# A change to a kernel

A Trainium2 kernel in raw Bass. Each change is traced through the code before it is run; then its result is given, and at the end why.

## The inputs

From the reference program:

~~~python
kernel_name = 'mk_decoder_preln_d1_seqx_r4_0b03f2'
~~~

The reference program's inputs, by name, type and shape:

~~~text
x: float32 [4, 512, 512]
fside_BxS2xS2_0: float32 [4, 512, 512]
ctx_1024: float32 [4, 512, 256]
L0_attn_Wq: float32 [2, 512, 512]
L0_attn_Wk: float32 [2, 512, 512]
L0_attn_Wv: float32 [2, 512, 512]
L0_attn_Wg: float32 [2, 512, 512]
L0_attn_Wo: float32 [2, 512, 512]
L0_attn_gn_gamma: float32 [2, 512]
L0_attn_gn_beta: float32 [2, 512]
L0_attn_W1: float32 [2, 512, 2048]
L0_attn_b1: float32 [2, 2048]
L0_attn_W2: float32 [2, 2048, 512]
L0_attn_b2: float32 [2, 512]
L0_attn_ln_gamma: float32 [512]
L0_attn_ln_beta: float32 [512]
L0_ffn_router_weight: float32 [8, 512]
L0_ffn_sh_gate: float32 [2048, 512]
L0_ffn_sh_up: float32 [2048, 512]
L0_ffn_sh_down: float32 [512, 2048]
L0_ffn_r_gate: float32 [256, 512]
L0_ffn_r_up: float32 [256, 512]
L0_ffn_r_down: float32 [512, 256]
~~~

## The kernel

This version passes the check below. Parts that the changes do not touch are left out, as marked.

~~~python
import concourse.bass as bass
from concourse import mybir
from contextlib import ExitStack
P = 128
BATCH, SEQ, DIM = 4, 512, 512
LAYERS, HEADS, FF = 2, 8, 2048
HEAD = DIM // HEADS
KT = DIM // P
TT = SEQ // P
CHUNKS = 4
FT = FF // CHUNKS // P
INTER, MOE = 2048, 256
# ... lines 13 to 16 left out
EXPERTS = 8
EPS = 1e-5
QEPS = 1e-6
QMAX = 127.0
MAGIC = 1.5 * 2 ** 23
SHARED = INTER // GW
MASK_AT = [0, 512, 896, 1152]
SCOLS = 1280
GROUPS = [(0, 0, 512), (512, 1, 384), (896, 2, 384)]
I_DVE = ["stats", "aggr", "vareps", "xn"]
LN_DVE = ["stats", "aggr", "vareps", "xn", "lo0", "lo1", "lo2", "lo3"]
# ... lines 28 to 37 stand in the diff
AT_POOL = ["gate"]
F_PE = ["h0", "h1", "h2", "h3"]
F_ACT = ["h0", "h1", "h2", "h3"]
F_DVE = ["lo0", "lo1", "lo2", "lo3"]
F_POOL = ["hi0", "hi1", "hi2", "hi3"]
FT_PE = ["o0", "o1", "o2", "o3"]
FT_DVE = ["o0", "o1", "o2", "o3"]
QK = {1: KT, 2: QI // P}
# ... lines 46 to 58 left out
G_ACT = ["g0", "g1"]
G_DVE = ["p0", "p1", "lo0", "lo1"]
# ... lines 61 to 64 left out
def at(item, steps, name):
    return item * len(steps) + (steps.index(name) + 1)
def decoder_kernel(nc, x, wa_attn, wb_attn, wa_ffn, wb_ffn, params, b2, consts, decay,
# ... lines 68 to 72 left out
    with ExitStack() as ctx:
# ... lines 74 to 77 left out
        X = sb("resid", [P, BATCH * TT, DIM], f32)
        XT = sb("xT", [P, 2, BATCH, KT, SEQ], f32r)
# ... lines 80 to 83 left out
        OP = sb("operands", [P, 8192], f32r)
        WK = sb("work", [P, 3584], f32)
        xn = sb("x_norm", [P, TT, DIM], f32)
        xtmp = sb("x_affine", [P, 2, SEQ], f32)
        ident = sb("ident", [P, P], f32)
        causal = sb("causal", [P, P], f32)
# ... lines 90 to 93 left out
        dec = sb("decay", [P, CHUNKS, 2, TT, 2], f32)
        half = sb("minus_half", [P, 8], f32)
        one = sb("one", [P, 1], f32)
# ... lines 97 to 99 left out
        rstd = sb("rstd", [P, TT], f32)
        ysum = sb("y_sum", [P, 8], f32)
        ymean = sb("y_mean", [P, 8], f32)
        yssq = sb("y_sumsq", [P, 8], f32)
        yvar = sb("y_var", [P, 8], f32)
        yrs = sb("y_rstd", [P, 8], f32)
        bank = [ctx.enter_context(nc.psum_tensor(f"bank{i}", [P, 512], f32)) for i in range(8)]
        ones = sb("ones", [P, P], f32)
        identb = sb("ident_bf16", [P, P], bf16)
        Rraw = sb("router_raw", [P, KT, EXPERTS], f32)
        R = sb("router", [P, 2, KT, EXPERTS], f32r)
# ... lines 111 to 116 left out
        w_rows = {1: rawA[:, :].rearrange("p (t n) -> p t n", t=4),
                  2: WK[:, 0:1024].rearrange("p (t n) -> p t n", t=4)}
        hrows = rawB[:, :].rearrange("p (t n) -> p t n", t=4)
        xT_q = WK[:, 1024:2048].bitcast(bf16).rearrange("p (k n) -> p k n", k=KT)
        wT_q = WK[:, 2048:3072].bitcast(bf16).rearrange("p (k n) -> p k n", k=KT)
        row = WK[:, 3072:3584]
        diag = xtmp[:, :, :].rearrange("p a (k n) -> p a k n", k=KT)
        qrow = xtmp[:, :, :].rearrange("p a n -> p (a n)").bitcast(bf16).rearrange("p (t n) -> p t n", t=4)
        G = OP[:, 0:4096].rearrange("p (i s f n) -> p i s f n", i=2, s=2, f=2)
        wg = WA[:, :, :].rearrange("p s (r k n) -> p s r k n", r=2, k=KT)
# ... lines 127 to 133 stand in the diff
        H = OP[:, :].rearrange("p (i s f n) -> p i s f n", i=2, s=2, f=FT)
        w1 = WA[:, :, :].rearrange("p s (k n) -> p s k n", k=KT)
        w2 = WB[:, :, :].rearrange("p s (k n) -> p s k n", k=FT)
        vraw = WK[:, 0:512]
# ... lines 138 to 143 stand in the diff
        lng, lnb = prm[:, 0:4], prm[:, 4:8]
        gn = prm[:, 8:24].rearrange("p (a c) -> p a c", a=2)
        b1 = prm[:, 24:56].rearrange("p (c f) -> p c f", f=FT)
        loaded = sem("consts_loaded")
        halves = sem("minus_half_set")
# ... lines 149 to 157 left out
        a_pe, a_act, a_dve, a_pool = sem("attn_pe"), sem("attn_act"), sem("attn_dve"), sem("attn_pool")
        at_pe, at_act, at_dve, at_pool = (sem("attn_out_pe"), sem("attn_out_act"),
# ... lines 160 to 168 left out
        def f(ap):
            return ap.bitcast(f32)
        def split_product(pe, out_, w, v, start, stop):
            (wh, wl), (vh, vl) = w, v
            pe.matmul(out_, wh, vh, start=start, stop=False)
            pe.matmul(out_, wh, vl, start=False, stop=False)
            return pe.matmul(out_, wl, vh, start=False, stop=stop)
        def hl(ap, *i):
            return ap[(slice(None), 0, *i)], ap[(slice(None), 1, *i)]
# ... lines 178 to 181 left out
        NITEM = CHUNKS * BATCH
        @block.sync
        def _(sp):
# ... lines 185 to 205 left out
            def load_quant(b):
                sp.dma_start(rawB[:, :].rearrange("p (t n) -> p t n", t=TT),
                             x[bass.ds(b * SEQ, SEQ), :].rearrange("(t p) n -> p t n", p=P)).then_inc(x0_in, 16)
                sp.dma_start(rawA[:, :], q_w[bass.ds(b, 1), :, :].rearrange("o p n -> p (o n)")).then_inc(q_in, 16)
                sp.dma_start(WK[:, 0:1024], q_ctx[bass.ds(b, 1), :, :].rearrange("o p n -> p (o n)")).then_inc(qc_in, 16)
# ... lines 211 to 223 left out
        def _(pe):
            pe.wait_ge(loaded, LOADS)
            pe.wait_ge(halves, 5)
            def ln_transpose(n, free):
                pe.wait_ge(ln_dve, at(n, LN_DVE, "xn"))
                for k in range(KT):
                    if k < 2:
                        if free:
                            free(k)
                    else:
                        pe.wait_ge(ln_act, at(n, LN_ACT, f"x{k - 2}"))
                    for t in range(TT):
                        mm = pe.transpose(bank[k % 2][:, t * P:(t + 1) * P], xn[:, t, k * P:(k + 1) * P], ident[:, :])
                    mm.then_inc(ln_pe, 1)
            def xt_ready(n):
# ... lines 239 to 313 stand in the diff
                        pe.wait_ge(at_dve, at(i - 1, AT_DVE, f"o{t + 2}"))
                    split_product(pe, bank[6 + t % 2][:, :],
                                  (gated[:, 0, t * P:(t + 1) * P], gated[:, 1, t * P:(t + 1) * P]),
                                  (WB[:, 0, 0:DIM], WB[:, 1, 0:DIM]), True, True).then_inc(at_pe, 1)
            def attn_chunk(base, gc, ln0):
                chunk0 = ln0 is not None
                pe.wait_ge(wa_hi, gc + 1)
                pe.wait_ge(wa_lo, gc + 2)
                for b in range(BATCH):
                    i = base + b
# ... lines 324 to 336 stand in the diff
            def ffn_head(b, i, chunk0, ln0, first):
                for ft in range(FT):
                    if not first:
                        pe.wait_ge(f_act, at(i - 1, F_ACT, f"h{ft}"))
                    for k in range(KT):
                        mm = split_product(pe, bank[ft][:, :], hl(w1, k, slice(ft * P, (ft + 1) * P)), hl(XT, b, k),
                                           k == 0, k == KT - 1)
                    mm.then_inc(f_pe, 1)
                if chunk0 and b + 1 < BATCH:
                    ln_transpose(ln0 + b + 1, lambda k: pe.wait_ge(f_act, at(i, F_ACT, f"h{k}")))
            def ffn_out(b, i, first):
                pe.wait_ge(f_dve, at(i, F_DVE, "lo3"))
                pe.wait_ge(f_pool, at(i, F_POOL, "hi3"))
                for t in range(TT):
                    if t >= 2:
                        pe.wait_ge(ft_dve, at(i, FT_DVE, f"o{t - 2}"))
                    elif not first:
                        pe.wait_ge(ft_dve, at(i - 1, FT_DVE, f"o{t + 2}"))
                    for k in range(FT):
                        mm = split_product(pe, bank[6 + t % 2][:, :], hl(H[:, b % 2], k, slice(t * P, (t + 1) * P)),
                                           hl(w2, k), k == 0, k == FT - 1)
                    mm.then_inc(ft_pe, 1)
            def ffn_chunk(base, gc, ln0):
# ... lines 360 to 362 left out
                for b in range(BATCH):
                    i = base + b
                    first = chunk0 and b == 0
                    if chunk0:
                        xt_ready(ln0 + b)
                    ffn_head(b, i, chunk0, ln0, first)
                    if not first:
# ... lines 370 to 373 left out
            with pe.Fori(0, LAYERS) as layer:
                base, gc, ln0 = layer * NITEM, layer * 2 * CHUNKS, layer * 2 * BATCH
                ln_transpose(ln0, None)
                attn_chunk(base, gc, ln0)
# ... lines 378 to 384 stand in the diff
                with pe.Fori(1, CHUNKS) as c:
                    ffn_chunk(base + c * BATCH, gc + CHUNKS + c, None)
                ffn_out(BATCH - 1, base + NITEM - 1, False)
            def quant_stage(b, s):
                K = QK[s]
                W = w_rows[s]
# ... lines 391 to 394 left out
                for k in range(K):
                    if k >= 2:
                        pe.wait_ge(q_dve, at(b, Q_DVE, f"x{k - 2}_{s}"))
                    for t in range(TT):
                        mm = pe.transpose(bank[k % 2][:, t * P:(t + 1) * P], xrows[:, t, k * P:(k + 1) * P], ident[:, :])
                    mm.then_inc(q_pe, 1)
                pe.wait_ge([q_in, qc_in][s - 1], 16 * (b + 1))
                for k in range(K):
                    if k >= 2:
                        pe.wait_ge(q_dve, at(b, Q_DVE, f"w{k - 2}_{s}"))
                    for t in range(TT):
                        mm = pe.transpose(bank[6 + k % 2][:, t * P:(t + 1) * P], W[:, t, k * P:(k + 1) * P], ident[:, :])
                    mm.then_inc(q_pe, 1)
                pe.wait_ge(q_dve, at(b, Q_DVE, f"diag_{s}"))
                for a in range(2):
                    for k in range(K):
                        mm = pe.matmul(bank[2 + a][:, k * P:(k + 1) * P], ones[:, :], diag[:, a, k, :], start=True, stop=True)
                    mm.then_inc(q_pe, 1)
                pe.wait_ge(q_act, at(b, Q_ACT, f"xq_{s}"))
                for k in range(K):
                    for t in range(TT):
                        mm = pe.transpose(bank[k].bitcast(bf16)[:, t * P:(t + 1) * P] if k < 2 else
# ... lines 417 to 420 left out
                for k in range(4):
                    mm = pe.matmul(bank[2][:, k * P:(k + 1) * P], ones[:, :], diag[:, 0, k, :], start=True, stop=True)
                mm.then_inc(q_pe, 1)
                pe.wait_ge(q_act, at(b, Q_ACT, f"wq_{s}"))
                for k in range(K):
                    for t in range(4):
                        mm = pe.transpose([bank[6], bank[7], bank[3], bank[0]][k].bitcast(bf16)[:, t * P:(t + 1) * P],
# ... lines 428 to 430 left out
                for t in range(TT):
                    if t >= 2:
                        pe.wait_ge(q_dve, at(b, Q_DVE, f"o{t - 2}_{s}"))
                    for k in range(K):
                        mm = pe.matmul(bank[4 + t % 2][:, :], xT_q[:, k, t * P:(t + 1) * P], wT_q[:, k, :],
# ... lines 436 to 440 left out
            def mlp_head(b, i, chunk0, first):
                for n, (role, ft) in enumerate([(0, 0), (1, 0), (0, 1), (1, 1)]):
                    if not first:
                        sem_, steps, name = (g_act, G_ACT, f"g{ft}") if role == 0 else (g_dve, G_DVE, f"p{ft}")
                        pe.wait_ge(sem_, at(i - 1, steps, name))
                    for k in range(KT):
                        mm = split_product(pe, bank[n][:, :], hl(wg, role, k, slice(ft * P, (ft + 1) * P)), hl(XT, b, k),
# ... lines 448 to 450 left out
                    def free(k):
                        if k == 0:
                            pe.wait_ge(g_act, at(i, G_ACT, "g0"))
                        else:
                            pe.wait_ge(g_dve, at(i, G_DVE, "p0"))
                    ln_transpose(LN_LAST + b + 1, free)
            def mlp_out(b, i, first):
                pe.wait_ge(g_dve, at(i, G_DVE, "lo1"))
                for t in range(TT):
# ... lines 460 to 463 left out
                    for k in range(2):
                        mm = split_product(pe, bank[6 + t % 2][:, :], hl(G[:, b % 2], k, slice(t * P, (t + 1) * P)),
                                           hl(wd, k), k == 0, k == 1)
                    mm.then_inc(gt_pe, 1)
            def mlp_chunk(base, gc, chunk0):
                pe.wait_ge(wa_hi, gc + 1)
                pe.wait_ge(wa_lo, gc + 2)
                for b in range(BATCH):
                    i = base + b
                    first = chunk0 and b == 0
# ... lines 474 to 487 left out
            pe.wait_ge(r_dve, 1 + R_DVE.index("weights"))
            for bt in range(BATCH * TT):
                b, t = divmod(bt, TT)
                for k in range(KT):
                    (xh, xl) = hl(XT, b, k, slice(t * P, (t + 1) * P))
                    mm = split_product(pe, bank[4][:, bt * EXPERTS:(bt + 1) * EXPERTS], (xh, xl), hl(R, k), k == 0, k == KT - 1)
            mm.then_inc(r_pe, 1)
# ... lines 495 to 497 left out
        def _(act):
            act.wait_ge(loaded, LOADS)
            def split_in(gc, last_use):
                act.wait_ge(rawA_in, 16 * (gc + 1))
                last_use()
                act.activation(WA[:, 0, :], rawA[:, :], ACT.Copy).then_inc(wa_hi, 1)
            def split_out(gc, cols, last_use):
                act.wait_ge(rawB_in, 16 * (gc + 1))
                last_use()
                act.activation(WB[:, 0, 0:cols], rawB[:, 0:cols], ACT.Copy).then_inc(wb_hi, 1)
            def ln_affine(n):
                for k in range(KT):
# ... lines 510 to 514 left out
                                   scale=lng[:, k:k + 1], bias=lnb[:, k:k + 1]).then_inc(ln_act, 1)
            def attn_chunk(base, gc, ln0, lc):
                chunk0 = ln0 is not None
                split_in(gc, lambda: None if chunk0 else act.wait_ge(a_pe, at(base - 1, A_PE, "g")))
# ... lines 519 to 548 stand in the diff
                act.wait_ge(gn_col, lc + 1)
                act.wait_ge(at_pe, at(i, AT_PE, "t"))
                act.activation(gt, bank[4][:, :], ACT.Identity, scale=gncol[:, 0:1],
                               bias=gncol[:, 1:2]).then_inc(at_act, 1)
            def attn_tail_hi(i):
                act.wait_ge(at_pool, at(i, AT_POOL, "gate"))
                act.activation(gated[:, 0, :], gt, ACT.Copy).then_inc(at_act, 1)
            def ffn_chunk(base, gc, ln0, lc):
# ... lines 557 to 562 left out
                act.activation(b1col[:, :], b1[:, bass.ds(lc, 1), :].rearrange("p o f -> p (o f)"), ACT.Copy).then_inc(b1_col, 1)
                act.wait_ge(b1_col, lc + 1)
                for b in range(BATCH):
                    i = base + b
                    first = chunk0 and b == 0
# ... lines 568 to 590 left out
            def quant_stage(b, s):
                K = QK[s]
                D = K * P
                W = w_rows[s]
# ... lines 595 to 599 left out
                for k in range(K):
                    act.wait_ge(q_pe, at(b, Q_PE, f"xq{k}_{s}"))
                    src = (bank[k] if k < 2 else bank[4 + k % 2]).bitcast(bf16)[:, 0:SEQ]
                    ins = act.activation(xT_q[:, k, :], src, ACT.Copy)
# ... lines 604 to 650 left out
        def _(dve):
# ... lines 652 to 659 left out
            def split_in(gc):
                dve.wait_ge(wa_hi, gc + 1)
                dve.tensor_tensor(WA[:, 1, :], rawA[:, :], f(WA[:, 0, :]), ALU.subtract).then_inc(wa_lo, 1)
            def split_out(gc, cols):
                dve.wait_ge(wb_hi, gc + 1)
                dve.tensor_tensor(WB[:, 1, 0:cols], rawB[:, 0:cols], f(WB[:, 0, 0:cols]), ALU.subtract).then_inc(wb_lo, 1)
            def ln_stats(n, b):
                for t in range(TT):
                    ins = dve.bn_stats(stats[:, t, :], X[:, b * TT + t, :])
                ins.then_inc(ln_dve, 1)
                dve.wait_ge(ln_dve, at(n, LN_DVE, "stats"))
                dve.memset(ve[:, :], 0.0)
                for t in range(TT):
                    ins = dve.bn_aggr(mv[:, t, :], stats[:, t, :])
                ins.then_inc(ln_dve, 1)
                dve.wait_ge(ln_dve, at(n, LN_DVE, "aggr"))
                dve.tensor_scalar(ve[:, :], mv[:, :, 1], EPS, None, ALU.add).then_inc(ln_dve, 1)
                dve.wait_ge(ln_pool, at(n, LN_POOL, "rstd"))
                for t in range(TT):
                    ins = dve.tensor_scalar(xn[:, t, :], X[:, b * TT + t, :], mv[:, t, 0:1], rstd[:, t:t + 1],
                                            ALU.subtract, ALU.mult)
                ins.then_inc(ln_dve, 1)
            def ln_low(n, b):
                for k in range(KT):
                    dve.wait_ge(ln_pool, at(n, LN_POOL, f"hi{k}"))
                    dve.tensor_tensor(XT[:, 1, b, k, :], xtmp[:, k % 2, :], f(XT[:, 0, b, k, :]), ALU.subtract).then_inc(ln_dve, 1)
            def low(dst, full, hi):
                return dve.tensor_tensor(dst, full, f(hi), ALU.subtract)
            def attn_chunk(base, gc, ln0, c):
                chunk0 = ln0 is not None
                split_in(gc)
                for b in range(BATCH):
# ... lines 692 to 726 stand in the diff
                dve.tensor_scalar(ymean[:, :], ysum[:, :], 1.0 / HEAD, None, ALU.mult).then_inc(a_dve, 1)
                dve.wait_ge(a_dve, at(i, A_DVE, "ymean"))
                dve.tensor_tensor(y8, y8, ymean[:, :].unsqueeze(2).to_broadcast([P, 8, HEAD]), ALU.subtract).then_inc(a_dve, 1)
# ... lines 730 to 743 stand in the diff
                chunk0 = ln0 is not None
                split_in(gc)
                for b in range(BATCH):
                    i = base + b
                    first = chunk0 and b == 0
                    for ft in range(FT):
                        dve.wait_ge(f_pool, at(i, F_POOL, f"hi{ft}"))
                        low(H[:, b % 2, 1, ft, :], hid[:, ft, :], H[:, b % 2, 0, ft, :]).then_inc(f_dve, 1)
                    if chunk0 and b + 1 < BATCH:
                        ln_stats(ln0 + b + 1, b + 1)
                        add_b2(layer, b + 1, ln0 + b + 1)
                        ln_low(ln0 + b + 1, b + 1)
                    if not first:
# ... lines 757 to 759 left out
            def ffn_tail(i, b):
                for t in range(TT):
                    dve.wait_ge(ft_pe, at(i, FT_PE, f"o{t}"))
                    dve.tensor_tensor(X[:, b * TT + t, :], X[:, b * TT + t, :], bank[6 + t % 2][:, :], ALU.add).then_inc(ft_dve, 1)
            def add_b2(layer, b, n):
                dve.wait_ge(b2_in, 16 * (layer + 1))
                dve.wait_ge(ln_dve, at(n, LN_DVE, "xn"))
                dve.tensor_tensor(X[:, b * TT:(b + 1) * TT, :], X[:, b * TT:(b + 1) * TT, :],
                                  b2row[:, :].unsqueeze(1).to_broadcast([P, TT, DIM]), ALU.add).then_inc(b2_added, 1)
            for b in range(BATCH):
                dve.wait_ge(x_in[b], 16)
                for t in range(TT):
                    ins = dve.bn_stats(stats[:, t, :], X[:, b * TT + t, :])
                ins.then_inc(i_dve, 1)
                dve.wait_ge(i_dve, at(b, I_DVE, "stats"))
                for t in range(TT):
                    ins = dve.bn_aggr(mv[:, t, :], stats[:, t, :])
                ins.then_inc(i_dve, 1)
                dve.wait_ge(i_dve, at(b, I_DVE, "aggr"))
                dve.tensor_scalar(ve[:, :], mv[:, :, 1], EPS, None, ALU.add).then_inc(i_dve, 1)
                dve.wait_ge(i_pool, b + 1)
                for t in range(TT):
                    Xt = X[:, b * TT + t, :]
                    ins = dve.tensor_scalar(Xt, Xt, mv[:, t, 0:1], rstd[:, t:t + 1], ALU.subtract, ALU.mult)
                ins.then_inc(i_dve, 1)
            dve.wait_ge(i_dve, BATCH * len(I_DVE))
            with dve.Fori(0, LAYERS) as layer:
                base, gc, ln0 = layer * NITEM, layer * 2 * CHUNKS, layer * 2 * BATCH
                ln_stats(ln0, 0)
                ln_low(ln0, 0)
                attn_chunk(base, gc, ln0, 0)
# ... lines 791 to 797 stand in the diff
                ln_low(ln0 + BATCH, 0)
                ffn_chunk(base, gc + CHUNKS, ln0 + BATCH, layer)
                with dve.Fori(1, CHUNKS) as c:
                    ffn_chunk(base + c * BATCH, gc + CHUNKS + c, None, layer)
                ffn_tail(base + NITEM - 1, BATCH - 1)
            AX_, AW, WI, RA, S_, RS, XM, XS, XR, WM, WS, WR = range(12)
            def quant_stage(b, s):
                K = QK[s]
                D = K * P
                W = w_rows[s]
# ... lines 808 to 823 left out
                dve.tensor_tensor(qs[:, RA, 0:K], qs[:, AX_, 0:K], qs[:, WI, 0:K], ALU.mult).then_inc(q_dve, 1)
# ... lines 825 to 829 left out
                for a, r in enumerate((S_, RS)):
                    for k in range(K):
                        ins = dve.tensor_scalar(diag[:, a, k, :], ident[:, :], qs[:, r, k:k + 1], None, ALU.mult)
                ins.then_inc(q_dve, 1)
                def rounded(V, recip, mul):
                    for t in range(4):
                        ins = dve.tensor_scalar(V[:, t, 0:D], V[:, t, 0:D], qs[:, recip, t:t + 1], -QMAX, ALU.mult, ALU.max)
# ... lines 837 to 857 left out
                for k in range(4):
                    ins = dve.tensor_scalar(diag[:, 0, k, :], ident[:, :], qs[:, WS, k:k + 1], None, ALU.mult)
# ... lines 860 to 912 left out
            def mlp_tail(i, b, routed):
                for t in range(TT):
# ... lines 915 to 919 left out
                    else:
                        dve.tensor_tensor(Xt, Xt, bank[6 + t % 2][:, :], ALU.add).then_inc(gt_dve, 1)
            dve.wait_ge(r_hi, 1)
            dve.tensor_tensor(R[:, 1, :, :], Rraw[:, :, :], f(R[:, 0, :, :]), ALU.subtract).then_inc(r_dve, 1)
# ... lines 924 to 931 left out
            dve.wait_ge(r_dve, 1 + R_DVE.index("logits"))
            for t in range(BATCH * TT):
                ins = dve.max(top[:, t, :], lg[:, t, :])
            ins.then_inc(r_dve, 1)
            dve.wait_ge(r_dve, 1 + R_DVE.index("top"))
            dve.tensor_tensor(rt[:, 0, :], top[:, :, 1], top[:, :, 0], ALU.subtract).then_inc(r_dve, 1)
            dve.wait_ge(r_act, 1)
            dve.tensor_scalar(rt[:, 2, :], rt[:, 1, :], 1.0, None, ALU.add).then_inc(r_dve, 1)
            dve.wait_ge(r_dve, 1 + R_DVE.index("den"))
            dve.reciprocal(rt[:, 3, :], rt[:, 2, :]).then_inc(r_dve, 1)
            dve.wait_ge(r_dve, 1 + R_DVE.index("rden"))
            dve.tensor_tensor(rt[:, 4, :], rt[:, 1, :], rt[:, 3, :], ALU.mult).then_inc(r_dve, 1)
            dve.wait_ge(r_dve, 1 + R_DVE.index("w2"))
            dve.tensor_tensor(rt[:, 5, :], rt[:, 3, :], rt[:, 4, :], ALU.add).then_inc(r_dve, 1)
            dve.wait_ge(r_dve, 1 + R_DVE.index("comb"))
            mlp_chunk(SHARED * BATCH, ADEPTH + SHARED, False, routed=True)
            mlp_tail(GITEM - 1, BATCH - 1, True)
        @block.gpsimd
        def _(pool):
            pool.wait_ge(loaded, LOADS)
# ... lines 952 to 958 stand in the diff
                for k in range(KT):
                    pool.wait_ge(ln_act, at(n, LN_ACT, f"x{k}"))
                    round_high(XT[:, 0, b, k, :], xtmp[:, k % 2, :]).then_inc(ln_pool, 1)
            def gate(i, b):
                pool.wait_ge(at_act, at(i, AT_ACT, "t"))
                pool.tensor_tensor(gt, gt, sg[:, b % 2, :], ALU.mult).then_inc(at_pool, 1)
            def attn_chunk(base, ln0):
                chunk0 = ln0 is not None
                for b in range(BATCH):
                    i = base + b
                    if chunk0 and b + 1 < BATCH:
                        ln_high(ln0 + b + 1, b + 1)
# ... lines 971 to 990 stand in the diff
                    pool.tensor_tensor(yrs[:, :], yvar[:, :], half[:, :], ALU.pow).then_inc(a_pool, 1)
            def ffn_chunk(base, ln0):
                chunk0 = ln0 is not None
                for b in range(BATCH):
                    i = base + b
                    for ft in range(FT):
# ... lines 997 to 999 left out
                        round_high(H[:, b % 2, 0, ft, :], hid[:, ft, :]).then_inc(f_pool, 1)
                    if chunk0 and b + 1 < BATCH:
                        ln_high(ln0 + b + 1, b + 1)
            for b in range(BATCH):
                pool.wait_ge(i_dve, at(b, I_DVE, "vareps"))
                pool.tensor_tensor(rstd[:, :], ve[:, :], half[:, 0:TT], ALU.pow).then_inc(i_pool, 1)
            with pool.Fori(0, LAYERS) as layer:
                base, ln0 = layer * NITEM, layer * 2 * BATCH
                ln_high(ln0, 0)
# ... lines 1009 to 1016 left out
            def quant_stage(b, s):
# ... lines 1018 to 1021 left out
                W = w_rows[s]
# ... lines 1023 to 1028 left out
            def mlp_chunk(base, chunk0):
                for b in range(BATCH):
                    i = base + b
                    for ft in range(2):
# ... lines 1033 to 1035 left out
                        round_high(G[:, b % 2, 0, ft, :], hid[:, ft, :]).then_inc(g_pool, 1)
# ... lines 1037 to 1043 left out
def kernel(**inputs):
# ... lines 1045 to 1057 left out
    arrays = {
        "x_rows": I["x"].reshape(BATCH * SEQ, DIM),
        "wa_attn": np.concatenate([np.stack([column_blocks(I["L0_attn_W" + r][l], P) for r in "qkvg"], 2)
                                   .reshape(CHUNKS, P, -1) for l in L]),
        "wb_attn": np.concatenate([row_blocks(I["L0_attn_Wo"][l], P) for l in L]),
        "wa_ffn": np.concatenate([column_blocks(I["L0_attn_W1"][l], FF // CHUNKS) for l in L]),
        "wb_ffn": np.concatenate([row_blocks(I["L0_attn_W2"][l], FF // CHUNKS) for l in L]),
        "param_columns": np.concatenate([columns(I["L0_attn_" + n]) for n in
                                         ("ln_gamma", "ln_beta", "gn_gamma", "gn_beta", "b1")], 1),
        "b2": I["L0_attn_b2"],
# ... lines 1068 to 1074 stand in the diff
    arrays["quant_w"] = np.stack([row_blocks(w, QO)[0] for w in I["fside_BxS2xS2_0"]])
    arrays["quant_ctx"] = np.stack([row_blocks(w, DIM)[0] for w in I["ctx_1024"]])
    gate, up = (np.concatenate([column_blocks(I["L0_ffn_" + p + n].T, GW) for p in ("sh_", "r_")]) for n in ("gate", "up"))
    arrays["wa_mlp"] = np.concatenate([gate, up], 2)
    arrays["wb_mlp"] = np.concatenate([row_blocks(I["L0_ffn_" + p + "down"].T, GW) for p in ("sh_", "r_")])
    arrays["router_w"] = column_blocks(I["L0_ffn_router_weight"].T, EXPERTS)[0]
    nc = bacc.Bacc("TRN2", target_bir_lowering=False, num_devices=1)
    arrays = {k + "_dram": np.ascontiguousarray(v) for k, v in arrays.items()}
    args = [nc.dram_tensor(k, v.shape, mybir.dt.from_np(v.dtype), kind="ExternalInput").ap() for k, v in arrays.items()]
    out = nc.dram_tensor("out_dram", (BATCH * SEQ, DIM), mybir.dt.float32, kind="ExternalOutput").ap()
    decoder_kernel(nc, *args, out)
    r = run(nc, [arrays], core_ids=[0])
    return r.results[0]["out_dram"].reshape(BATCH, SEQ, DIM)
~~~

## The check

Each version is built for the chip and then run in the instruction-level simulator with its race detector on. The run must end, and the outputs must be finite and agree with the reference within bounds. A version can fail by a data race, a semaphore race, a deadlock, NaN or inf, wrong values, a read of memory that it has not written, or a refusal by the build. The simulator fills memory that was never written with NaN and refuses most reads of bytes that still belong to an earlier tile.

## Change 1, to the kernel above

~~~diff
--- before.py
+++ after.py
@@ -28,10 +28,11 @@
 LN_POOL = ["rstd", "hi0", "hi1", "hi2", "hi3"]
 LN_PE = ["t0", "t1", "t2", "t3"]
 LN_ACT = ["x0", "x1", "x2", "x3"]
-A_PE = ["v", "q", "k", "g", "vt", "s0", "s1", "s2", "s3", "s4", "s5", "y"]
-A_ACT = ["v", "q", "k", "g", "s0", "s1", "s2", "s3", "s4", "s5"]
-A_DVE = ["q", "k", "v", "s0", "s1", "s2", "s3", "s4", "s5", "y", "ysum", "ymean", "yc", "ysq", "yvar", "yn"]
-A_POOL = ["vhi", "vlo", "s0", "s1", "s2", "s3", "s4", "s5", "ysq", "rstd"]
+A_PE = ["q", "k", "v", "s0", "s1", "g", "vt", "s2", "s3", "s4", "s5", "y"]
+A_ACT = ["q", "k", "v", "s0", "s1", "g", "s2", "s3", "s4", "s5", "y"]
+A_DVE = ["q", "k", "m0", "m1", "s0", "s1", "v", "m2", "m3", "s2", "s3", "m4", "m5", "s4", "s5",
+         "y", "ysum", "ymean", "yc", "ysq", "yvar", "yn"]
+A_POOL = ["vhi", "vlo", "ysq", "rstd"]
 AT_PE = ["t", "o0", "o1", "o2", "o3"]
 AT_ACT = ["t", "hi"]
 AT_DVE = ["lo", "o0", "o1", "o2", "o3"]
@@ -127,7 +128,7 @@
         wd = WB[:, :, 0:1024].rearrange("p s (k n) -> p s k n", k=2)
         qT = OP[:, 0:1024].rearrange("p (s n) -> p s n", s=2)
         kT = OP[:, 1024:2048].rearrange("p (s n) -> p s n", s=2)
-        vH = OP[:, 2048:3072].rearrange("p (s t n) -> p s t n", s=2, t=TT)
+        vH = OP[:, 2048:3072].rearrange("p (t r s n) -> p t r s n", t=TT, r=2, s=2)
         S = OP[:, 3072:3072 + 4 * SCOLS].rearrange("p (r s n) -> p r s n", r=2, s=2)
         gated = WB[:, :, 1536:2048]
         wq4 = WA[:, :, :].rearrange("p s (r k n) -> p s r k n", r=4, k=KT)
@@ -138,6 +139,7 @@
         vdec = WK[:, 512:1024]
         sg = WK[:, 1024:2048].rearrange("p (i n) -> p i n", i=2)
         y = WK[:, 2048:2560]
+        ylow = WK[:, 2560:3072].rearrange("p (t r n) -> p t r n", t=TT, r=2)
         ysq = WK[:, 2560:3072]
         gt = WK[:, 3072:3584]
         hid = WK[:, 0:2048].rearrange("p (f n) -> p f n", f=FT)
@@ -239,75 +241,46 @@
                 pe.wait_ge(ln_dve, at(n, LN_DVE, "lo3"))
                 pe.wait_ge(ln_pool, at(n, LN_POOL, "hi3"))
                 pe.wait_ge(ln_act, at(n, LN_ACT, "x3"))
-            def attn_head(b, i, chunk0, ln0, first):
-                for n, role in enumerate(["v", "q", "k", "g"]):
-                    if n < 2 and not first:
-                        pe.wait_ge(a_act, at(i - 1, A_ACT, ["k", "g"][n]))
-                        if n == 0:
-                            pe.wait_ge(a_dve, at(i - 1, A_DVE, "k"))
-                    if n == 2:
-                        pe.wait_ge(a_act, at(i, A_ACT, "v"))
-                    if n == 3:
-                        pe.wait_ge(a_dve, at(i, A_DVE, "q"))
-                    w = ["q", "k", "v", "g"].index(role)
-                    for k in range(KT):
-                        mm = split_product(pe, bank[n % 2][:, :], hl(wq4, w, k), hl(XT, b, k), k == 0, k == KT - 1)
-                    mm.then_inc(a_pe, 1)
-                if chunk0 and b + 1 < BATCH:
-                    def free(k):
-                        if k == 0:
-                            pe.wait_ge(a_act, at(i, A_ACT, "k"))
-                            pe.wait_ge(a_dve, at(i, A_DVE, "k"))
-                        else:
-                            pe.wait_ge(a_act, at(i, A_ACT, "g"))
-                    ln_transpose(ln0 + b + 1, free)
-            def attn_rest(i, first):
-                pe.wait_ge(a_act, at(i, A_ACT, "v"))
-                if not first:
-                    pe.wait_ge(at_act, at(i - 1, AT_ACT, "t"))
-                for t in range(TT):
-                    mm = pe.transpose(bank[4][:, t * P:(t + 1) * P], vraw[:, t * P:(t + 1) * P], ident[:, :])
+            def attn_role(b, role, n):
+                for k in range(KT):
+                    mm = split_product(pe, bank[n][:, :], hl(wq4, "qkvg".index(role), k), hl(XT, b, k), k == 0, k == KT - 1)
                 mm.then_inc(a_pe, 1)
-                pe.wait_ge(a_act, at(i, A_ACT, "k"))
-                pe.wait_ge(a_dve, at(i, A_DVE, "k"))
-                for g in range(6):
-                    col, m0, n = GROUPS[g // 2]
-                    r = g % 2
-                    if g >= 2:
-                        pe.wait_ge(a_dve, at(i, A_DVE, f"s{g - 2}"))
+            def attn_scores(i, pair, first):
+                col, m0, n = GROUPS[pair]
+                for r in range(2):
+                    if pair:
+                        pe.wait_ge(a_dve, at(i, A_DVE, f"s{2 * pair - 2 + r}"))
                     elif not first:
-                        pe.wait_ge(a_dve, at(i - 1, A_DVE, f"s{g + 4}"))
+                        pe.wait_ge(a_dve, at(i - 1, A_DVE, f"s{4 + r}"))
                     rows = slice(64 * r, 64 * r + 64)
-                    for m in ([0], [1], [2, 3])[g // 2]:
-                        w = SEQ - m * P
-                        o = bank[2 + r][:, MASK_AT[m] - col:MASK_AT[m] - col + w]
+                    for m in ([0], [1], [2, 3])[pair]:
+                        o = bank[2 + r][:, MASK_AT[m] - col:MASK_AT[m] - col + SEQ - m * P]
                         mm = split_product(pe, o,
                                            (kT[rows, 0, m * P:(m + 1) * P], kT[rows, 1, m * P:(m + 1) * P]),
                                            (qT[rows, 0, m * P:SEQ], qT[rows, 1, m * P:SEQ]), True, True)
                     mm.then_inc(a_pe, 1)
-            def attn_values(i, first):
-                pe.wait_ge(a_pool, at(i, A_POOL, "s5"))
-                pe.wait_ge(a_act, at(i, A_ACT, "s5"))
-                if not first:
-                    pe.wait_ge(a_dve, at(i - 1, A_DVE, "y"))
-                for r in range(2):
-                    for n in range(TT):
-                        o = bank[5][:, n * P + HEAD * r:n * P + HEAD * r + HEAD]
+            def attn_values(i):
+                pe.wait_ge(a_pool, at(i, A_POOL, "vlo"))
+                for n in range(TT):
+                    pe.wait_ge(a_dve, at(i, A_DVE, f"s{min(2 * n, 4) + 1}"))
+                    for r in range(2):
+                        o = bank[5 - r][:, n * P:(n + 1) * P]
                         for m in range(n + 1):
                             c = MASK_AT[m] + (n - m) * P
-                            mm = split_product(pe, o, (S[:, r, 0, c:c + P], S[:, r, 1, c:c + P]),
-                                               (vH[:, 0, m, HEAD * r:HEAD * r + HEAD],
-                                                vH[:, 1, m, HEAD * r:HEAD * r + HEAD]), m == 0, m == n)
+                            pe.matmul(o, S[:, r, 0, c:c + P], vH[:, m, r, :, :].rearrange("p s n -> p (s n)"),
+                                      start=m == 0, stop=False)
+                            mm = pe.matmul(o[:, 0:HEAD], S[:, r, 1, c:c + P], vH[:, m, r, 0, :],
+                                           start=False, stop=m == n)
                 mm.then_inc(a_pe, 1)
             def attn_out_transpose(i):
                 pe.wait_ge(a_dve, at(i, A_DVE, "yn"))
                 for t in range(TT):
                     mm = pe.transpose(bank[4][:, t * P:(t + 1) * P], y[:, t * P:(t + 1) * P], ident[:, :])
                 mm.then_inc(at_pe, 1)
-            def attn_out(i, first):
+            def attn_out(i, tiles, first):
                 pe.wait_ge(at_act, at(i, AT_ACT, "hi"))
                 pe.wait_ge(at_dve, at(i, AT_DVE, "lo"))
-                for t in range(TT):
+                for t in tiles:
                     if t >= 2:
                         pe.wait_ge(at_dve, at(i, AT_DVE, f"o{t - 2}"))
                     elif not first:
@@ -324,13 +297,34 @@
                     first = chunk0 and b == 0
                     if chunk0:
                         xt_ready(ln0 + b)
-                    attn_head(b, i, chunk0, ln0, first)
+                    if not first:
+                        pe.wait_ge(a_act, at(i - 1, A_ACT, "v"))
+                    attn_role(b, "q", 0)
+                    if not first:
+                        pe.wait_ge(a_act, at(i - 1, A_ACT, "g"))
+                    attn_role(b, "k", 1)
+                    pe.wait_ge(a_dve, at(i, A_DVE, "q"))
+                    attn_role(b, "v", 0)
                     if not first:
                         attn_out_transpose(i - 1)
-                    attn_rest(i, first)
-                    if not first:
-                        attn_out(i - 1, chunk0 and b == 1)
-                    attn_values(i, first)
+                    pe.wait_ge(a_dve, at(i, A_DVE, "k"))
+                    attn_scores(i, 0, first)
+                    attn_role(b, "g", 1)
+                    pe.wait_ge(a_act, at(i, A_ACT, "v"))
+                    if not first:
+                        pe.wait_ge(at_act, at(i - 1, AT_ACT, "t"))
+                    for t in range(TT):
+                        mm = pe.transpose(bank[4][:, t * P:(t + 1) * P], vraw[:, t * P:(t + 1) * P], ident[:, :])
+                    mm.then_inc(a_pe, 1)
+                    attn_scores(i, 1, first)
+                    if not first:
+                        attn_out(i - 1, (0, 1), chunk0 and b == 1)
+                    attn_scores(i, 2, first)
+                    if chunk0 and b + 1 < BATCH:
+                        ln_transpose(ln0 + b + 1, lambda k: pe.wait_ge(a_act, at(i, A_ACT, "vg"[k])))
+                    if not first:
+                        attn_out(i - 1, (2, 3), False)
+                    attn_values(i)
                     if b == 0:
                         pe.wait_ge(wb_hi, gc + 1)
                         pe.wait_ge(wb_lo, gc + 2)
@@ -378,7 +372,7 @@
                 with pe.Fori(1, CHUNKS) as c:
                     attn_chunk(base + c * BATCH, gc + c, None)
                 attn_out_transpose(base + NITEM - 1)
-                attn_out(base + NITEM - 1, False)
+                attn_out(base + NITEM - 1, range(TT), False)
                 pe.wait_ge(at_dve, at(base + NITEM - 1, AT_DVE, "o3"))
                 ln_transpose(ln0 + BATCH, None)
                 ffn_chunk(base, gc + CHUNKS, ln0 + BATCH)
@@ -519,30 +513,39 @@
                 for b in range(BATCH):
                     i = base + b
                     first = chunk0 and b == 0
+                    act.wait_ge(a_pe, at(i, A_PE, "q"))
+                    act.activation(qT[:, 0, :], bank[0][:, :], ACT.Copy).then_inc(a_act, 1)
+                    if b == 1:
+                        attn_columns(lc)
+                    act.wait_ge(a_pe, at(i, A_PE, "k"))
+                    act.activation(kT[:, 0, :], bank[1][:, :], ACT.Copy).then_inc(a_act, 1)
                     act.wait_ge(a_pe, at(i, A_PE, "v"))
                     act.activation(vraw, bank[0][:, :], ACT.Copy).then_inc(a_act, 1)
-                    if b == 1:
-                        attn_columns(lc)
-                    act.wait_ge(a_pe, at(i, A_PE, "q"))
-                    act.activation(qT[:, 0, :], bank[1][:, :], ACT.Copy).then_inc(a_act, 1)
-                    act.wait_ge(a_pe, at(i, A_PE, "k"))
-                    act.activation(kT[:, 0, :], bank[0][:, :], ACT.Copy).then_inc(a_act, 1)
+                    if not first:
+                        attn_tail_t(i - 1, lc - 1 if b == 0 else lc)
+                    attn_scores_hi(i, 0)
                     act.wait_ge(a_pe, at(i, A_PE, "g"))
                     if not (chunk0 and b < 2):
                         act.wait_ge(at_pool, at(i - 2, AT_POOL, "gate"))
                     act.activation(sg[:, b % 2, :], bank[1][:, :], ACT.Silu).then_inc(a_act, 1)
+                    if not first:
+                        attn_tail_hi(i - 1)
+                    attn_scores_hi(i, 1)
+                    attn_scores_hi(i, 2)
                     if chunk0 and b + 1 < BATCH:
                         ln_affine(ln0 + b + 1)
-                    if not first:
-                        attn_tail_t(i - 1, lc - 1 if b == 0 else lc)
-                    for g in range(6):
-                        col, m0, n = GROUPS[g // 2]
-                        act.wait_ge(a_pe, at(i, A_PE, f"s{g}"))
-                        act.activation(S[:, g % 2, 0, col:col + n], bank[2 + g % 2][:, 0:n], ACT.Copy).then_inc(a_act, 1)
-                        if g == 1 and not first:
-                            attn_tail_hi(i - 1)
                     if b == 0:
                         split_out(gc, DIM, lambda: None if chunk0 else act.wait_ge(at_pe, at(i - 1, AT_PE, "o3")))
+                    act.wait_ge(a_pe, at(i, A_PE, "y"))
+                    for r in range(2):
+                        ins = act.activation(ylow[:, :, r, :], bank[5 - r][:, :].rearrange("p (t s n) -> p t s n", t=TT, s=2)[:, :, 1, :],
+                                             ACT.Copy)
+                    ins.then_inc(a_act, 1)
+            def attn_scores_hi(i, pair):
+                col, m0, n = GROUPS[pair]
+                for r in range(2):
+                    act.wait_ge(a_dve, at(i, A_DVE, f"m{2 * pair + r}"))
+                    act.activation(S[:, r, 0, col:col + n], bank[2 + r][:, 0:n], ACT.Copy).then_inc(a_act, 1)
             def attn_columns(lc):
                 act.activation(gncol[:, :], gn[:, :, bass.ds(lc, 1)].rearrange("p a o -> p (a o)"), ACT.Copy).then_inc(gn_col, 1)
             def attn_tail_t(i, lc):
@@ -692,35 +695,52 @@
                     i = base + b
                     first = chunk0 and b == 0
                     dve.wait_ge(a_act, at(i, A_ACT, "q"))
-                    low(qT[:, 1, :], bank[1][:, :], qT[:, 0, :]).then_inc(a_dve, 1)
+                    low(qT[:, 1, :], bank[0][:, :], qT[:, 0, :]).then_inc(a_dve, 1)
                     dve.wait_ge(a_act, at(i, A_ACT, "k"))
-                    low(kT[:, 1, :], bank[0][:, :], kT[:, 0, :]).then_inc(a_dve, 1)
-                    if chunk0 and b + 1 < BATCH:
-                        ln_stats(ln0 + b + 1, b + 1)
-                        ln_low(ln0 + b + 1, b + 1)
+                    low(kT[:, 1, :], bank[1][:, :], kT[:, 0, :]).then_inc(a_dve, 1)
+                    attn_mask(i, 0)
+                    attn_scores_low(i, 0)
                     dve.wait_ge(a_pe, at(i, A_PE, "vt"))
                     dve.tensor_tensor(vdec.rearrange("p (t r n) -> p t r n", t=TT, r=2),
                                       bank[4][:, :].rearrange("p (t r n) -> p t r n", t=TT, r=2),
                                       dec[:, bass.ds(c, 1), 0, :, :].rearrange("p o t r -> p (o t) r").unsqueeze(3).to_broadcast([P, TT, 2, HEAD]),
                                       ALU.mult).then_inc(a_dve, 1)
-                    for g in range(6):
-                        col, m0, n = GROUPS[g // 2]
-                        dve.wait_ge(a_act, at(i, A_ACT, f"s{g}"))
-                        low(S[:, g % 2, 1, col:col + n], bank[2 + g % 2][:, 0:n], S[:, g % 2, 0, col:col + n]).then_inc(a_dve, 1)
-                        if g == 1 and not first:
-                            attn_tail_lo(i - 1)
-                    if not first:
-                        attn_tail_out(i - 1, (b - 1) % BATCH)
+                    attn_mask(i, 1)
+                    attn_scores_low(i, 1)
+                    if not first:
+                        attn_tail_lo(i - 1)
+                        attn_tail_out(i - 1, (b - 1) % BATCH, (0, 1))
+                    attn_mask(i, 2)
+                    attn_scores_low(i, 2)
+                    if chunk0 and b + 1 < BATCH:
+                        ln_stats(ln0 + b + 1, b + 1)
+                        ln_low(ln0 + b + 1, b + 1)
+                    if not first:
+                        attn_tail_out(i - 1, (b - 1) % BATCH, (2, 3))
                     if b == 0:
                         split_out(gc, DIM)
                     attn_norm(i, c)
+            def attn_mask(i, pair):
+                col, m0, n = GROUPS[pair]
+                for r in range(2):
+                    dve.wait_ge(a_pe, at(i, A_PE, f"s{2 * pair + r}"))
+                    for m in ([0], [1], [2, 3])[pair]:
+                        tile = bank[2 + r][:, MASK_AT[m] - col:MASK_AT[m] - col + P]
+                        ins = dve.tensor_tensor(tile, tile, causal[:, :], ALU.mult)
+                    ins.then_inc(a_dve, 1)
+            def attn_scores_low(i, pair):
+                col, m0, n = GROUPS[pair]
+                for r in range(2):
+                    dve.wait_ge(a_act, at(i, A_ACT, f"s{2 * pair + r}"))
+                    low(S[:, r, 1, col:col + n], bank[2 + r][:, 0:n], S[:, r, 0, col:col + n]).then_inc(a_dve, 1)
             def attn_norm(i, c):
                 y8 = y.rearrange("p (g n) -> p g n", n=HEAD)
-                dve.wait_ge(a_pe, at(i, A_PE, "y"))
-                dve.tensor_tensor(y.rearrange("p (t r n) -> p t r n", t=TT, r=2),
-                                  bank[5][:, :].rearrange("p (t r n) -> p t r n", t=TT, r=2),
-                                  dec[:, bass.ds(c, 1), 1, :, :].rearrange("p o t r -> p (o t) r").unsqueeze(3).to_broadcast([P, TT, 2, HEAD]),
-                                  ALU.mult).then_inc(a_dve, 1)
+                dve.wait_ge(a_act, at(i, A_ACT, "y"))
+                for r in range(2):
+                    ins = dve.tensor_tensor(y.rearrange("p (t r n) -> p t r n", t=TT, r=2)[:, :, r, :],
+                                            bank[5 - r][:, :].rearrange("p (t s n) -> p t s n", t=TT, s=2)[:, :, 0, :],
+                                            ylow[:, :, r, :], ALU.add)
+                ins.then_inc(a_dve, 1)
                 dve.wait_ge(a_dve, at(i, A_DVE, "y"))
                 dve.tensor_reduce(ysum[:, :], y8, AX.X, ALU.add).then_inc(a_dve, 1)
                 dve.wait_ge(a_dve, at(i, A_DVE, "ysum"))
@@ -730,14 +750,16 @@
                 dve.wait_ge(a_pool, at(i, A_POOL, "ysq"))
                 dve.tensor_reduce(yssq[:, :], ysq.rearrange("p (g n) -> p g n", n=HEAD), AX.X, ALU.add).then_inc(a_dve, 1)
                 dve.wait_ge(a_dve, at(i, A_DVE, "ysq"))
-                dve.tensor_scalar(yvar[:, :], yssq[:, :], 1.0 / HEAD, EPS, ALU.mult, ALU.add).then_inc(a_dve, 1)
+                dve.scalar_tensor_tensor(out=yvar[:, :], in0=yssq[:, :], scalar=1.0 / HEAD,
+                                         in1=dec[:, bass.ds(c, 1), 1, :, :].rearrange("p o t r -> p (o t r)"),
+                                         op0=ALU.mult, op1=ALU.add).then_inc(a_dve, 1)
                 dve.wait_ge(a_pool, at(i, A_POOL, "rstd"))
                 dve.tensor_tensor(y8, y8, yrs[:, :].unsqueeze(2).to_broadcast([P, 8, HEAD]), ALU.mult).then_inc(a_dve, 1)
             def attn_tail_lo(i):
                 dve.wait_ge(at_act, at(i, AT_ACT, "hi"))
                 low(gated[:, 1, :], gt, gated[:, 0, :]).then_inc(at_dve, 1)
-            def attn_tail_out(i, b):
-                for t in range(TT):
+            def attn_tail_out(i, b, tiles):
+                for t in tiles:
                     dve.wait_ge(at_pe, at(i, AT_PE, f"o{t}"))
                     dve.tensor_tensor(X[:, b * TT + t, :], X[:, b * TT + t, :], bank[6 + t % 2][:, :], ALU.add).then_inc(at_dve, 1)
             def ffn_chunk(base, gc, ln0, layer):
@@ -791,7 +813,7 @@
                 with dve.Fori(1, CHUNKS) as c:
                     attn_chunk(base + c * BATCH, gc + c, None, c)
                 attn_tail_lo(base + NITEM - 1)
-                attn_tail_out(base + NITEM - 1, BATCH - 1)
+                attn_tail_out(base + NITEM - 1, BATCH - 1, range(TT))
                 dve.wait_ge(at_dve, at(base + NITEM - 1, AT_DVE, "o3"))
                 ln_stats(ln0 + BATCH, 0)
                 add_b2(layer, 0, ln0 + BATCH)
@@ -952,7 +974,7 @@
             pool.wait_ge(halves, 5)
             def round_high(hi, full):
                 return pool.tensor_tensor(hi, full, one[:, 0:1].to_broadcast([P, SEQ]) if len(full.shape) == 2 else
-                                          one[:, 0:1].unsqueeze(2).to_broadcast([P, TT, P]), ALU.mult)
+                                          one[:, 0:1].unsqueeze(2).to_broadcast([P, 8, HEAD]), ALU.mult)
             def ln_high(n, b):
                 pool.wait_ge(ln_dve, at(n, LN_DVE, "vareps"))
                 pool.tensor_tensor(rstd[:, :], ve[:, :], half[:, 0:TT], ALU.pow).then_inc(ln_pool, 1)
@@ -971,20 +993,11 @@
                     if not (chunk0 and b == 0):
                         gate(i - 1, (b - 1) % BATCH)
                     pool.wait_ge(a_dve, at(i, A_DVE, "v"))
-                    vd = vdec.rearrange("p (t n) -> p t n", t=TT)
-                    round_high(vH[:, 0, :, :], vd).then_inc(a_pool, 1)
+                    vd = vdec.rearrange("p (g n) -> p g n", n=HEAD)
+                    v8 = vH.rearrange("p t r s n -> p (t r) s n")
+                    round_high(v8[:, :, 0, :], vd).then_inc(a_pool, 1)
                     pool.wait_ge(a_pool, at(i, A_POOL, "vhi"))
-                    pool.tensor_tensor(vH[:, 1, :, :], vd, f(vH[:, 0, :, :]), ALU.subtract).then_inc(a_pool, 1)
-                    for g in range(6):
-                        pool.wait_ge(a_dve, at(i, A_DVE, f"s{g}"))
-                        c0 = MASK_AT[g // 2]
-                        if g < 4:
-                            part = S[:, g % 2, :, c0:c0 + P]
-                            m = causal[:, :].unsqueeze(1).to_broadcast([P, 2, P])
-                        else:
-                            part = S[:, g % 2, :, c0:SCOLS].rearrange("p s (m n) -> p s m n", n=P)[:, :, 0:3:2, :]
-                            m = causal[:, :].unsqueeze(1).unsqueeze(1).to_broadcast([P, 2, 2, P])
-                        pool.tensor_tensor(part, f(part), m, ALU.mult).then_inc(a_pool, 1)
+                    pool.tensor_tensor(v8[:, :, 1, :], vd, f(v8[:, :, 0, :]), ALU.subtract).then_inc(a_pool, 1)
                     pool.wait_ge(a_dve, at(i, A_DVE, "yc"))
                     pool.tensor_tensor(ysq, y, y, ALU.mult).then_inc(a_pool, 1)
                     pool.wait_ge(a_dve, at(i, A_DVE, "yvar"))
@@ -1068,7 +1081,7 @@
     }
     gammas = (1.0 - np.exp(np.linspace(np.log(1.0 / 32), np.log(1.0 / 128), HEADS))).astype(np.float32)
     steps = np.arange(SEQ) - SEQ // 2
-    decay = np.stack([gammas.astype(np.float64)[:, None] ** -steps, gammas.astype(np.float64)[:, None] ** steps])
+    decay = np.stack([gammas.astype(np.float64)[:, None] ** -steps, EPS * gammas.astype(np.float64)[:, None] ** (-2 * steps)])
     arrays["consts"] = np.concatenate([np.eye(P), np.triu(np.ones((P, P)))], 1).astype(np.float32)
     arrays["decays"] = (decay.reshape(2, CHUNKS, 2, TT, P).transpose(4, 1, 0, 3, 2)
                         .reshape(P, -1).astype(np.float32))
~~~

### Trace

1. The diff, hunk by hunk.
- Step lists: A_PE 12 names, A_ACT 11, A_DVE 22, A_POOL 4 (semaphores a_pe, a_act, a_dve, a_pool).
- vH becomes (t r s n) over the same OP[2048:3072]; new `ylow` on WK[2560:3072], over `ysq`.
- PE: roles reordered (q bank 0, k bank 1, v bank 0, g bank 1), scores by pair in banks 2 and 3, values in banks 5 and 4, attn_out split into (0,1) and (2,3).
- ACT: new order, tail_t and tail_hi moved earlier, ln_affine moved after all the scores, new step "y".
- DVE: causal masks in PSUM, ln_stats/ln_low moved after pair 2, tails moved, y summed from PSUM and ylow, yvar by scalar_tensor_tensor.
- Pool: round_high's 3-D broadcast is [P, 8, HEAD]; the S masks are removed.
- Host: second decay plane is EPS·gamma^(-2·steps).

2. Step lists against issue order. PE issues q, k, v, s0, s1, g, vt, s2..s5, y: 12, as listed. ACT issues q, k, v, s0, s1, g, s2..s5, y: 11. DVE issues q, k, m0, m1, s0, s1, v, m2, m3, s2, s3, m4, m5, s4, s5, y, ysum, ymean, yc, ysq, yvar, yn: 22. Pool issues vhi, vlo, ysq, rstd. All four agree, so each `at` names the intended increment.

3. Banks 0 and 1. Does v overwrite q in bank 0 before DVE has subtracted? `pe.wait_ge(a_dve, at(i, A_DVE, "q"))` stands before role v, and DVE q itself waits for ACT q. Does g overwrite k? `pe.wait_ge(a_dve, at(i, A_DVE, "k"))` precedes scores 0 and hence g. The next q waits for a_act "v" of i-1, the next k for "g" of i-1. Closed.

4. Banks 2 and 3. The mask waits a_pe s, ACT waits a_dve m, low waits a_act s, and the next pair waits a_dve s of the previous one. The mask operand is one PSUM tensor with SBUF `causal`, fp32 out; the Trainium skill's PSUM page allows one PSUM tensor input and 4-byte writes by VectorE. For pair 2 the tiles start at 0 and 1152-896=256, both diagonal blocks. Closed.

5. Banks 4 and 5. Values of i write bank 4 after `a_pool vlo`, which follows DVE "v", the last reader of vt. Bank 4's transpose for i-1 waits `yn` of i-1, after ACT y and DVE y have read both banks; vt waits `at_act` "t" of i-1. Each new n has start at m == 0, which clears bits of the bank but not the data (the Trainium skill's PSUM page), and the previous n is complete by then. Columns 64..127 of a group get no matmul with stop; the same page says last_mm has no observable effect. The values matmul puts S_hi·vh + S_lo·vh in columns 0..63 and S_hi·vl in 64..127, and y adds the two. Nothing against it here.

6. Waits in values: n=0 waits s1, n=1 s3, n=2 and n=3 s5; each needs tiles m ≤ n, which those pairs hold. ylow over ysq: Pool writes ysq after "yc", later than DVE's read of ylow; ACT's next ylow write follows a_pe "y" of i+1, after `yn` of i. Closed.

7. Group norm arithmetic. Dropping the factor g^s from y turns (g^s·d)/sqrt(g^(2s)·var+EPS) into d/sqrt(var+EPS·g^(-2s)), which is the new plane. The order (t r) matches y8's groups. Closed.

8. Now the queues with moved blocks. Pool's loop in attn_chunk begins, unchanged, with
`if chunk0 and b + 1 < BATCH: ln_high(ln0 + b + 1, b + 1)`
and only then comes `gate(i - 1, (b - 1) % BATCH)`. ln_high's first line is `pool.wait_ge(ln_dve, at(n, LN_DVE, "vareps"))`. Is that still met, now that DVE's ln_stats comes after pair 2, with ACT's tail_hi still before pair 1?

9. Layer 0, chunk 0, b=0 (i=0, first). Pool waits vareps of n=1. DVE does q, k, m0, m1, s0, s1, v, pairs 1 and 2, needing only PE and ACT; `first` skips tail_t and tail_hi, so ACT reaches s5. DVE runs ln_stats(1), Pool gives rstd, PE transposes, ACT applies ln_affine, Pool finishes hi3, then vhi and vlo, and PE does values. DVE and Pool complete the norm. No stall at b=0.

10. b=1 (i=1, not first, b+1=2 < 4).
- Pool: ln_high(2, 2) first, waiting for ln_dve ≥ 2·8+3 = 19. ln_dve stands at 16 after n=0 and n=1. gate(0) is behind it in the queue.
- ACT: q, attn_columns, k, v, tail_t(0) (PE's transpose of item 0 has yn), s0, s1, then g (the gate wait is skipped as b < 2). a_act = 11+6 = 17. Next `attn_tail_hi(0)`: `act.wait_ge(at_pool, at(i, AT_POOL, "gate"))` with i=0, so at_pool ≥ 1; it is 0.
- DVE: q, k, m0, m1, s0, s1, v, m2, m3, then attn_scores_low(1, 1): a_act ≥ 11+7 = 18 for "s2". ACT's s2 stands behind attn_tail_hi(0).
- DVE's ln_stats(2), the only producer of ln_dve 19, comes after attn_scores_low(1, 2).

11. Can another path break it? at_pool is incremented in the printed code only by `gate`, called on Pool after ln_high. Could Pool run gate past the waiting ln_high? The wait sits in Pool's own program, and the Trainium skill calls GpSimd's queue strict FIFO, as are ScalarE's and VectorE's. Could a_act reach 18 otherwise? ACT's next increment of it is s2. So the cycle is Pool ln_high → DVE ln_stats → DVE low s2 → ACT s2 → ACT tail_hi → Pool gate → Pool ln_high. PE meanwhile stops at attn_out(0), waiting for `at_act` "hi" of item 0. Sync has no part in these counts.

12. Was this closed before? The earlier DVE code called ln_stats right after "k", and ACT called ln_affine before the tail, so Pool's ln_high could finish before the gate was asked for. Moving the two blocks without Pool's ln_high closes the loop.

13. Remaining places. round_high's new broadcast fits vd [P, 8, 64], and 2-D callers take the other branch. split_in still waits on "g", still the last role that reads WA. split_out at b=0 waits `o3` of i-1, which PE issues before values. These hold.

14. Weighing: no race or refused operand appears in the printed lines before b=1. The stall at chunk 0, b=1 of layer 0 needs no special timing; it is met on every schedule. The forecast is a hang with Pool, DVE, ACT and PE all waiting.

Verdict before the run: it deadlocks (chance of passing: 3 in 100).

### Result

The version deadlocked.

~~~text
DeadlockException: Deadlock detected!
simulate(): machine quiescent with 8 timeline(s) still parked — deadlock:
  Core 0: ACT waits for PL, PL waits for DVE, DVE waits for ACT.
  The program has branches, so an instruction said to be still to come may never run.
  Core 0: ACT is stuck at I-4964 (Activation, kernel.py:558): attn_out_pool (Sem130) is 0 and must be >= 1. PL I-8914 (TensorTensor, kernel.py:986) would add 1, but comes 10 instructions after I-8890, where PL is stuck; 7 more instructions would add to it.
  Core 0: PL is stuck at I-8890 (TensorTensor, kernel.py:980): ln_dve (Sem119) is 16 and must be >= 19. DVE I-6334 (BNStats, kernel.py:671) adds 1 on each pass of its loop, and DVE is stuck in that loop at I-6573; 95 more instructions would add to it.
  Core 0: DVE is stuck at I-6573 (TensorTensor, kernel.py:690): attn_act (Sem124) is 17 and must be >= 18. ACT I-4835 (Activation, kernel.py:517) adds 1 on each pass of its loop, and ACT is stuck in that loop at I-4964; 87 more instructions would add to it.
  Core 0: PE is stuck at I-9645 (FusedRegOps, just before kernel.py:175): attn_out_act (Sem128) is 1 and must be >= 2. ACT I-4948 (Activation, kernel.py:554) adds 1 on each pass of its loop, and ACT is stuck in that loop at I-4964; 15 more instructions would add to it.
  Core 0: SP is stuck at I-9622 (FusedRegOps, just before kernel.py:197): w_in_lo (Sem111) is 2 and must be >= 3. DVE I-6381 (TensorTensor, kerne
~~~

## Trying a fix

Steps 10 and 11 found this cycle. The message matches: ACT lacks attn_out_pool 1 from `gate`, PL waits in `ln_high` for ln_dve 19 with 16 reached, and DVE waits for attn_act 18 with 17 reached. Pool's `ln_high` must follow `gate`, as DVE's `ln_stats` now follows the scores.

~~~diff
--- before.py
+++ after.py
@@ -989,6 +989,4 @@
                 for b in range(BATCH):
                     i = base + b
-                    if chunk0 and b + 1 < BATCH:
-                        ln_high(ln0 + b + 1, b + 1)
                     if not (chunk0 and b == 0):
                         gate(i - 1, (b - 1) % BATCH)
@@ -999,4 +997,6 @@
                     pool.wait_ge(a_pool, at(i, A_POOL, "vhi"))
                     pool.tensor_tensor(v8[:, :, 1, :], vd, f(v8[:, :, 0, :]), ALU.subtract).then_inc(a_pool, 1)
+                    if chunk0 and b + 1 < BATCH:
+                        ln_high(ln0 + b + 1, b + 1)
                     pool.wait_ge(a_dve, at(i, A_DVE, "yc"))
                     pool.tensor_tensor(ysq, y, y, ALU.mult).then_inc(a_pool, 1)
~~~

`gate` now needs only ACT's "t", so ACT reaches s2 and DVE reaches `ln_stats`. Pool finishes vlo, then serves `ln_high` before it waits for "yc", the order in which DVE asks. Every Pool semaphore keeps its increment order, so no count changes. The remaining risk is a fault that the early stall hid, in the partly stopped value groups, the new norm arithmetic or a left-out line. Chance of passing: 85 in 100.

The patched version passed the check.

The run confirms that the patched version ends, and that its outputs agree with the reference within the check's bounds; it was not run on a chip. It does not show which of the two moved places matters. The patch cures the fault and gives up no part of the change. Pool's vhi and vlo no longer stand behind `ln_high`. Delaying ACT's `attn_tail_hi` alone would not break the cycle: DVE's `attn_tail_lo(i - 1)`, which stands before `ln_stats`, waits for its "hi", and that still needs the gate.

## Why change 1 failed

The rule that decides the case comes from the code: each engine meets its waits in program order, so a wait at the head of Pool's item holds back `gate`, whatever `gate` itself needs. The Trainium skill's PSUM page calls the ScalarE, VectorE and GpSimdE queues strict FIFO, so a chip would hang too; not run. Before the change, DVE's `ln_stats`, PE's `ln_transpose` and ACT's `ln_affine` all stood ahead of the previous item's tail, so Pool could finish `ln_high` and reach `gate`.

The trace in hindsight. The forecast was right. Steps 10 and 11 decided it, and the message bears out their counts, their cycle and PE's stop at `attn_out(0)`. Step 11's statement about `at_pool` was confined to the printed code; the message lists further instructions that would add to it, all still to come, so the cycle stands. The pass of the patched version supports, in the simulator, what steps 3 to 7 and 13 closed.

To carry over. When a change moves a producer block later on one engine or a consumer's tail earlier on another, walk the unchanged third engine's program too, at the first item where both the prefetch and the previous item's tail run.
